# Macaron transformer layer: half-step FFNs around relative-position attention, float32

A Trainium2 kernel in raw Bass, and a series of changes to it. Each change is traced through the code, then its result is given.

The layer runs as a front phase (first FFN, projections), an attention phase over 128 head and batch units of eight 128-query tiles, and a closing phase (output projection, second FFN). In the attention phase every engine walks the same software pipeline, `rounds`, over 1024 tiles: a first round of 16 steps, a `Fori` loop, and a longer last round. Positional scores are copied out of PSUM, stored to DRAM with row pitch `PITCH` = 1025 and read back with row pitch 1024, which performs the relative shift. The vector engine then adds the content scores and finds the row extreme, the Pool engine subtracts it, the tensor engine transposes, the scalar engine exponentiates, and the tensor engine multiplies by the values in quads of four tiles. Counting semaphores order all of this, with eight-slot rings for `pos_out` and `pos_in` and pairs of buffers for the per-unit data.

## The inputs

The reference program's inputs, by name, type and shape:

~~~text
L0_attn_x: float32 [8, 1024, 256]
L0_attn_ln_g: float32 [256]
L0_attn_ln_b: float32 [256]
L0_attn_Wq: float32 [256, 256]
L0_attn_bq: float32 [256]
L0_attn_Wk: float32 [256, 256]
L0_attn_bk: float32 [256]
L0_attn_Wv: float32 [256, 256]
L0_attn_bv: float32 [256]
L0_attn_Wp: float32 [256, 256]
L0_attn_Wo: float32 [256, 256]
L0_attn_bo: float32 [256]
L0_attn_u_bias: float32 [16, 16]
L0_attn_v_bias: float32 [16, 16]
L0_ffn_weight: float32 [256, 256]
L0_ffn_aux_weight1: float32 [256, 256]
L0_ffn_aux_weight2: float32 [256, 256]
L0_ffn_bias: float32 [256]
~~~

## The kernel

This version passes the check below. Parts that the changes do not touch are left out, as marked.

~~~python
from contextlib import ExitStack
import concourse.bass as bass
from concourse import mybir
F32 = mybir.dt.float32
ALU = mybir.AluOpType
ACT = mybir.ActivationFunctionType
P = 128
B, S, D, H = 8, 1024, 256, 16
DH = D // H
C = D // P
EPS = 1e-5
SCALE = DH ** -0.5
STRIP = 32
GAPS = 4
HALF = S // 2
TILES = S // P
UNITS = H * B
NT = UNITS * TILES
BODY = 2 * TILES
LEAD = 8
READ_LAG = 4
RING = 8
PITCH = S + 1
QUAD = 4
VW = 32
GROUP = 4
ROWS = GROUP * P
GROUPS = B * S // ROWS
HEAD_RING, X1_RING, X2_RING = 3, 4, 5
X_RING = 5
BIAS_LOADS, VECTOR_LOADS = 4, 14
QK_STORES = 5 * C
def at_once(eng, sem, value):
    eng.wait_ge(sem, value)
    eng.nop(nofuse=True)
def broadcast_groups(row, n=GROUP):
    return row.unsqueeze(1).to_broadcast([P, n, D])
def row_stats(eng, src, stats):
    for t in range(GROUP):
        ins = eng.bn_stats(stats[:, t, :], src[:, t, :])
    return ins
def row_moments(eng, stats, moments):
    for t in range(GROUP):
        ins = eng.bn_aggr(moments[:, t, :], stats[:, t, :])
    return ins
def normal_rows(eng, src, moments, scale, out):
    for t in range(GROUP):
        ins = eng.tensor_scalar(out[:, t, :], src[:, t, :], moments[:, t, 0:1], scale[:, t:t + 1],
                                ALU.subtract, ALU.mult)
    return ins
def turn_rows(eng, bank0, src, ident):
    for c in range(C):
        for t in range(GROUP):
            ins = eng.transpose(bank0[:, c, t * P:(t + 1) * P], src(t, c), ident[:, :])
    return ins
def rows_times(eng, banks, xT, w):
    for t in range(GROUP):
        for c in range(C):
            ins = eng.matmul(banks[:, t // 2, (t % 2) * D:(t % 2 + 1) * D],
                             xT[:, c, t * P:(t + 1) * P], w[:, c, :], start=(c == 0), stop=(c == C - 1))
    return ins
def front_phase(nc, keep, a):
    with ExitStack() as ctx:
        def sb(name, shape, dt=F32):
            return ctx.enter_context(nc.sbuf_tensor("fr_" + name, shape, dt))
        def ring(n, name, shape, dt=F32):
            return [sb(f"{name}{k}", shape, dt) for k in range(n)]
        def sem(name):
            return ctx.enter_context(nc.semaphore("fr_" + name))
        def sems(n, name):
            return [sem(f"{name}{k}") for k in range(n)]
# ... lines 72 to 80 left out
        pos = sb("pos", [P, C, S])
        zeros = sb("zeros", [P, 2 * TILES])
        ffn_in, bias_in, vectors_in, pos_w_in, score_zero, pos_out, pos_keys_in = (
            sem(n) for n in ("ffn_in", "bias_in", "vectors_in", "pos_w_in", "score_zero", "pos_out", "pos_keys_in"))
        (qk_dealt, pos_dealt, pos_blank, w_turned, w_copied, aux_mm, aux_copied, w3_mm, w3_copied, zeroed, halved, ln_b_spread, bias_mm, bq_k_ready,
         qkv_scaled, pos_mm, pos_copied) = (
            sem(n) for n in ("qk_dealt", "pos_dealt", "pos_blank", "w_turned", "w_copied", "aux_mm", "aux_copied", "w3_mm", "w3_copied", "zeroed", "halved",
                             "ln_b_spread", "bias_mm", "bq_k_ready", "qkv_scaled", "pos_mm", "pos_copied"))
        LN_G, LN_B, BQ, BK, U, V = range(6)
# ... lines 90 to 97 left out
        ps_a, ps_b = (ctx.enter_context(nc.psum_tensor(f"fr_ps_{n}", [P, 2, 512], F32)) for n in ("a", "b"))
        ps_qk = ctx.enter_context(nc.psum_tensor("fr_ps_qk", [P, 4, 512], F32))
# ... lines 100 to 104 left out
        (turned1, zT1, ffn, biased, tanhed, x1_ready, x1_bo_ready, turned2, zT2, qk_mm, q_copied, k_copied,
         v_mm, v_copied) = (
            sem(n) for n in ("turned1", "zT1", "ffn", "biased", "tanhed", "x1_ready", "x1_bo_ready", "turned2",
                             "zT2", "qk_mm", "q_copied", "k_copied", "v_mm", "v_copied"))
        rows = a["L0_attn_x"].rearrange("b (g t p) d -> p (b g) t d", p=P, t=GROUP)
        x1_rows = a["x1"].rearrange("(g t p) d -> p g t d", p=P, t=GROUP)
        value_rows = a["values"].rearrange("(b h) p n -> b p h n", b=B)
        block = ctx.enter_context(nc.Block())
        def real(g):
            return 0 <= g < GROUPS
        def chunks(w):
            return w.rearrange("(c p) n -> p c n", p=P)
        def by_feature(v):
            return v.rearrange("(c p) -> p c", p=P)
        def dealt(w):
            return w.rearrange("p (h c d) -> p c h d", c=C, d=DH // C)
        steps = range(-4, GROUPS + 1)
        @block.sync
        def _(sp):
            def load(g):
                sp.dma_start(x[g % X_RING][:, :, :], rows[:, g, :, :]).then_inc(x_in[g % X_RING], 16)
            load(0)
            for dst, src in ((w_ffn, "L0_ffn_weight"), (aux1, "L0_ffn_aux_weight1"), (aux2, "L0_ffn_aux_weight2")):
                sp.dma_start(dst[:, :, :], chunks(a[src])).then_inc(ffn_in, 16)
            load(1)
            sp.dma_start(wp_rows[:, :, :], chunks(a["L0_attn_Wp"])).then_inc(pos_w_in, 16)
# ... lines 131 to 138 left out
            for g in steps:
                if g == 0:
                    sp.wait_ge(pos_copied, 1)
                    for c in range(C):
                        sp.dma_start(a["pos_rows"][:, c * DH // C:(c + 1) * DH // C, :], pos[:, c, :])\
                            .then_inc(pos_out, 16)
                if g == 3:
                    sp.wait_ge(pos_out, 16 * C)
                    sp.wait_ge(pos_blank, 1)
                    for n in range(2):
# ... lines 149 to 185 left out
            def turn_weights():
                pe.wait_ge(ffn_in, 16 * 4)
                for k, w in enumerate((w_ffn, aux1)):
                    for c in range(C):
                        for r in range(C):
                            ins = pe.transpose(ps_qk[:, k, c * D + r * P:c * D + (r + 1) * P],
                                               w[:, r, c * P:(c + 1) * P], keep["ident"][:, :])
                ins.then_inc(w_turned, 1)
            def second_third():
                pe.wait_ge(w_copied, 1)
                for r in range(C):
                    for k in range(C):
                        ins = pe.matmul(ps_qk[:, 2, r * D:(r + 1) * D], turned_w[:, 1, k, r * P:(r + 1) * P],
                                        aux2[:, k, :], start=(k == 0), stop=(k == C - 1))
                ins.then_inc(aux_mm, 1)
# ... lines 201 to 212 left out
            def whole_ffn():
                pe.wait_ge(aux_copied, 1)
                for r in range(C):
                    for k in range(C):
                        ins = pe.matmul(ps_qk[:, 3, r * D:(r + 1) * D], turned_w[:, 0, k, r * P:(r + 1) * P],
                                        aux12[:, k, :], start=(k == 0), stop=(k == C - 1))
                ins.then_inc(w3_mm, 1)
# ... lines 220 to 282 left out
        def _(act):
            act.dma_start(keep["ident"][:, :], a["ident"]).then_inc(ffn_in, 16)
            with nc.allow_non_contiguous_dma(reason="vectors of 256 by feature"):
                act.dma_start(cols[:, LN_B, :], by_feature(a["L0_attn_ln_b"])).then_inc(bias_in, 16)
                for w, src in ((keep["wv"], "L0_attn_Wv"), (wq_rows, "L0_attn_Wq"), (wk_rows, "L0_attn_Wk")):
                    act.dma_start(w[:, :, :], chunks(a[src])).then_inc(bias_in, 16)
                act.dma_start(cols[:, LN_G, :], by_feature(a["L0_attn_ln_g"])).then_inc(vectors_in, 16)
                act.dma_start(bv_row[:, :], a["L0_attn_bv"].partition_broadcast(P)).then_inc(vectors_in, 16)
# ... lines 291 to 297 left out
            for dst, src in ((keep["b_ffn"], "L0_ffn_bias"), (keep["bo"], "L0_attn_bo")):
                act.dma_start(dst[:, :], a[src].partition_broadcast(P)).then_inc(vectors_in, 16)
            act.dma_start(keep["fold"][:, :], a["fold"]).then_inc(vectors_in, 16)
            act.wait_ge(w_turned, 1)
            act.activation(turned_w[:, :, :, :].rearrange("p k c n -> p k (c n)"), ps_qk[:, 0:2, :], ACT.Copy)\
# ... lines 303 to 345 left out
        def _(dve):
# ... lines 347 to 355 left out
            def statistics1(g):
                dve.wait_ge(x_in[g % X_RING], 16 * (g // X_RING + 1))
                row_stats(dve, x[g % X_RING], stats1[g % 2]).then_inc(stats1_ready, 1)
                at_once(dve, stats1_ready, g + 1)
                row_moments(dve, stats1[g % 2], moments1[g % 2]).then_inc(moments1_ready, 1)
                dve.wait_ge(moments1_ready, g + 1)
                dve.tensor_scalar(variance1[g % 2][:, :], moments1[g % 2][:, :, 1], EPS, None, ALU.add)\
                    .then_inc(variance1_ready, 1)
            def normalise1(g):
                dve.wait_ge(scale1_ready, g + 1)
                if real(g - 2):
                    dve.wait_ge(turned1, g - 1)
                normal_rows(dve, x[g % X_RING], moments1[g % 2], scale1[g % 2], z1[g % 2]).then_inc(z1_ready, 1)
            def add_bias(g):
                dve.wait_ge(ffn, g + 1)
                dve.tensor_tensor(act_in[g % 2][:, :, :], ps_b[:, :, :].rearrange("p a (t d) -> p (a t) d", d=D),
                                  broadcast_groups(keep["b_ffn"][:, :]), ALU.add).then_inc(biased, 1)
            def residual(g):
                dve.wait_ge(tanhed, g + 1)
                dve.scalar_tensor_tensor(x1[g % 2][:, :, :].rearrange("p t d -> p (t d)"),
                                         act_in[g % 2][:, :, :].rearrange("p t d -> p (t d)"), 0.5,
                                         x[g % X_RING][:, :, :].rearrange("p t d -> p (t d)"), ALU.mult, ALU.add)\
                    .then_inc(x1_ready, 1)
            def copy_values(g):
# ... lines 380 to 384 left out
                dve.tensor_tensor(dst[:, k * GROUP:(k + 1) * GROUP, :, :],
                                  ps_a[:, :, :].rearrange("p a (t h d) -> p (a t) h d", h=H, d=DH),
                                  broadcast_groups(keep["bv"][:, :]).rearrange("p t (h d) -> p t h d", d=DH),
                                  ALU.add).then_inc(v_copied, 1)
            def statistics2(g):
                dve.wait_ge(x1_ready, g + 1)
                row_stats(dve, x1[g % 2], stats2[g % 2]).then_inc(stats2_ready, 1)
                at_once(dve, stats2_ready, g + 1)
                row_moments(dve, stats2[g % 2], moments2[g % 2]).then_inc(moments2_ready, 1)
                dve.wait_ge(moments2_ready, g + 1)
                dve.tensor_scalar(variance2[g % 2][:, :], moments2[g % 2][:, :, 1], 1.0 + EPS, EPS * EPS, ALU.mult,
                                  ALU.add).then_inc(variance2_ready, 1)
            def add_bo(g):
                if g > 1:
                    dve.wait_ge(x1_out[g % 2], 16 * (g // 2))
                dve.tensor_tensor(x1_bo[g % 2][:, :, :], x1[g % 2][:, :, :], broadcast_groups(keep["bo"][:, :]),
                                  ALU.add).then_inc(x1_bo_ready, 1)
            def normalise2(g):
                dve.wait_ge(scale2_ready, g + 1)
                if real(g - 2):
                    dve.wait_ge(turned2, g - 1)
                normal_rows(dve, x1[g % 2], moments2[g % 2], scale2[g % 2], z2[g % 2]).then_inc(z2_ready, 1)
            def spread_ln_b():
# ... lines 408 to 410 left out
                ins.then_inc(ln_b_spread, 1)
                for w, src in (("wq", wq_rows), ("wk", wk_rows)):
                    for kk in range(C):
                        ins = dve.tensor_copy(keep[w][:, kk, :].rearrange("p (c h d) -> p c h d", c=C, h=H),
                                              dealt(src[:, kk, :]))
                ins.then_inc(qk_dealt, 1)
            def biases():
                dve.wait_ge(bias_mm, 1)
                dve.wait_ge(vectors_in, 16 * VECTOR_LOADS)
                dve.tensor_tensor(keep["bv"][:, :], ps_b[:, 0, 0:D], bv_row[:, :], ALU.add)
                dve.tensor_tensor(bq_k[:, :, :].rearrange("p i c -> p (i c)"), ps_b[:, 1, 0:4],
                                  cols[:, BQ:BK + 1, :].rearrange("p i c -> p (i c)"), ALU.add).then_inc(bq_k_ready, 1)
                dve.wait_ge(bq_k_ready, 1)
                dve.tensor_tensor(keep["b_qk"][:, 0, :], bq_k[:, 0, :], cols[:, U, :], ALU.add)
                dve.tensor_tensor(keep["b_qk"][:, 1, :], bq_k[:, 0, :], cols[:, V, :], ALU.add)
                dve.tensor_copy(keep["b_qk"][:, 2, :], bq_k[:, 1, :])
                for w in ("wq", "wk", "wv"):
# ... lines 428 to 455 left out
        def _(pool):
            pool.memset(keep["pos_keys"][P // 2:P, :], 0.0).then_inc(pos_blank, 1)
            pool.wait_ge(halved, 1)
            pool.wait_ge(pos_blank, 1)
            for g in steps:
                if real(g + 4):
                    pool.wait_ge(variance1_ready, g + 5)
                    pool.tensor_tensor(scale1[g % 2][:, :], variance1[g % 2][:, :], keep["minus_half"][:, :], ALU.pow)\
                        .then_inc(scale1_ready, 1)
                if real(g + 2):
                    pool.wait_ge(variance2_ready, g + 3)
                    pool.tensor_tensor(scale2[g % 2][:, :], variance2[g % 2][:, :], keep["minus_half"][:, :], ALU.pow)\
                        .then_inc(scale2_ready, 1)
def attention_phase(nc, keep, a):
    with ExitStack() as ctx:
        def sb(name, shape, dt=F32):
            return ctx.enter_context(nc.sbuf_tensor("at_" + name, shape, dt))
        def psum(name, shape):
            return ctx.enter_context(nc.psum_tensor("at_" + name, shape, F32))
        def sem(name):
            return ctx.enter_context(nc.semaphore("at_" + name))
        def sems(name, n):
            return [sem(f"{name}{k}") for k in range(n)]
        pos_out = sb("pos_out", [P, RING, S])
        pos_in = sb("pos_in", [P, RING, S])
        neg_max = sb("neg_max", [P, RING])
        prob = [sb(f"prob{k}", [P, TILES, QUAD * P]) for k in range(2)]
        left = [sb(f"left{k}", [P, S]) for k in range(2)]
        right = [sb(f"right{k}", [P, HALF]) for k in range(2)]
        v_in = [sb(f"v_in{k}", [P, P]) for k in range(2)]
        v_aug = [sb(f"v_aug{k}", [P, TILES, VW]) for k in range(2)]
        head_T = sb("head_T", [P, QUAD * P])
        inverse = sb("inverse", [P, QUAD])
        head = [sb(f"head{k}", [P, TILES * DH]) for k in range(2)]
        ps_pos, ps_con, ps_turn = (psum(n, [P, 2, 512]) for n in ("ps_pos", "ps_con", "ps_turn"))
        ps_pv, ps_head = psum("ps_pv", [P, 512]), psum("ps_head", [P, QUAD, P])
        written, read = sems("written", RING), sems("read", RING)
        q_in, k_in, vals_in, head_out = (sems(n, 2) for n in ("q_in", "k_in", "vals_in", "head_out"))
        first_in, p_ready = sem("first_in"), sem("p_ready")
        (pos_mm, pos_copied, con_mm, scored, shifted, turned, exped, pv_mm, pv_copied, head_mm, inverted,
         normed, v_ready, cleared, blanked) = (
            sem(n) for n in ("pos_mm", "pos_copied", "con_mm", "scored", "shifted", "turned", "exped",
                             "pv_mm", "pv_copied", "head_mm", "inverted", "normed", "v_ready", "cleared", "blanked"))
        class Tile:
            def __init__(self, r, t):
                self.r, self.t = r, t
                self.unit_in_body, self.i = t // TILES, t % TILES
                self.slot, self.side = t % RING, self.unit_in_body % 2
            def count(self, each=1, add=0):
                return self.r * (BODY * each) + (self.t * each + add)
            def rounds(self, n, add=0):
                return self.r * (16 * BODY // n) + 16 * (self.t // n + add)
            def units(self, each=1, add=0):
                return self.r * (2 * each) + (self.unit_in_body * each + add)
            def quads(self, add=0):
                return self.r * (BODY // QUAD) + (self.t // QUAD + add)
            def real(self):
                return not isinstance(self.r, int) or 0 <= self.r * BODY + self.t < NT
            def last_unit(self):
                return isinstance(self.r, int) and self.r * 2 + self.unit_in_body == UNITS - 1
            def past(self, n):
                return not isinstance(self.r, int) or self.r * BODY + self.t - n >= 0
            def unit(self):
                return self.r * 2 + self.unit_in_body
        def rounds(eng, step):
            last = NT // BODY - 1
            for t in range(BODY):
                step(0, t)
            with eng.Fori(1, last) as r:
                for t in range(BODY):
                    step(r, t)
            for t in range(BODY + 8):
                step(last, t)
        score_dram = a["scores"]
        block = ctx.enter_context(nc.Block())
        @block.sync
        def _(sp):
            def load_queries(u):
                if u.past(BODY):
                    at_once(sp, con_mm, u.units(TILES, -TILES))
                at_once(sp, pos_mm, u.units(TILES))
                rows = 2 * STRIP if u.last_unit() else P
                sp.dma_start(left[u.side][0:rows:2, :],
                             a["queries"][u.unit() + 1].rearrange("s d m -> (s d) m")[0:rows // 2, :])\
                    .then_inc(q_in[u.side], 16)
            def load_keys(u):
                if u.past(BODY):
                    at_once(sp, con_mm, u.units(TILES, -TILES))
                sp.dma_start(right[u.side][0:2 * STRIP:2, :], a["keys"][u.unit()].rearrange("n d m -> (n d) m"))\
                    .then_inc(k_in[u.side], 16)
            def load_values(u):
                if u.past(BODY):
                    at_once(sp, v_ready, u.units(1, -1))
                sp.dma_start(v_in[u.side][:, :], a["values"][u.unit(), :, :]).then_inc(vals_in[u.side], 16)
            def write(w):
                at_once(sp, pos_copied, w.count(1, 1))
                dst = score_dram[w.side, w.i * P * PITCH:(w.i + 1) * P * PITCH]
                sp.dma_start(dst.rearrange("(g u c) -> u g c", g=GAPS, c=PITCH)[:, :, 1:], pos_out[:, w.slot, :])\
                    .then_inc(written[w.slot], 16)
            def read_back(t):
                if t.i == 0:
                    at_once(sp, written[t.slot], t.rounds(RING, 1))
                if t.i + 1 < TILES:
                    n = Tile(t.r, t.t + 1)
                    at_once(sp, written[n.slot], n.rounds(RING, 1))
                if t.past(RING):
                    at_once(sp, turned, t.count(2, 2 - 2 * RING))
                src = score_dram[t.side, (t.i * P + 1) * S:(t.i * P + 1 + P) * S]
                sp.dma_start(pos_in[:, t.slot, :], src.rearrange("(g u c) -> u g c", g=GAPS, c=S))\
                    .then_inc(read[t.slot], 16)
            def store_head(t):
                at_once(sp, normed, t.units(2, 2))
                sp.dma_start(a["heads"][t.unit(), :, :].rearrange("(g u) n -> u g n", g=GAPS), head[t.side][:, :])\
                    .then_inc(head_out[t.side], 16)
            def step(r, t):
                w = Tile(r, t + LEAD)
                if w.real():
                    write(w)
                back = Tile(r, t + LEAD - READ_LAG)
                if back.real():
                    read_back(back)
                for at, load in ((0, load_queries), (1, load_keys), (2, load_values)):
                    if t % TILES == at and Tile(r, t - at + TILES).real():
                        load(Tile(r, t - at + TILES))
                done = Tile(r, t - TILES)
                if t % TILES == 5 and done.real():
                    store_head(done)
            sp.wait_ge(blanked, 1)
            sp.dma_start(left[1][2 * STRIP:P:2, :], a["queries"][0].rearrange("s d m -> (s d) m")[STRIP:2 * STRIP, :])\
                .then_inc(first_in, 16)
            load_queries(Tile(0, 0))
            load_keys(Tile(0, 0))
            load_values(Tile(0, 0))
            for w in range(LEAD):
                write(Tile(0, w))
                if w >= READ_LAG:
                    read_back(Tile(0, w - READ_LAG))
            rounds(sp, step)
            for k in range(2):
                sp.wait_ge(head_out[k], 16 * UNITS // 2)
        @block.tensor
        def _(pe):
            def strips(t, side, first, banks, signal):
                for n in range(2):
                    rows = slice(first + STRIP * n, first + STRIP * (n + 1))
                    ins = pe.matmul(banks[:, n, :], left[side][rows, t.i * P:(t.i + 1) * P],
                                    right[side][rows, :], start=True, stop=True)
                ins.then_inc(signal, 1)
            def content_room(t):
                if t.i == 0:
                    pe.wait_ge(q_in[t.side], t.r * 16 + 16)
                    pe.wait_ge(k_in[t.side], t.r * 16 + 16)
                if t.past(1):
                    pe.wait_ge(scored, t.count())
            def positional_room(t):
                if t.i == 0:
                    pe.wait_ge(p_ready, t.units(1, 1))
                if t.past(1):
                    pe.wait_ge(pos_copied, t.count())
            def turn(t):
                pe.wait_ge(shifted, t.count(1, 1))
                for n in range(2):
                    if t.past(1):
                        pe.wait_ge(exped, t.count(2, n - 1))
                    for j in range(4):
                        kt = 4 * n + j
                        ins = pe.transpose(ps_turn[:, n, j * P:(j + 1) * P],
                                           pos_in[:, t.slot, kt * P:(kt + 1) * P], keep["ident"][:, :])
                    ins.then_inc(turned, 1)
            def times_values(t, half):
                if half == 0:
                    pe.wait_ge(v_ready, t.units(1, 1))
                    pe.wait_ge(exped, t.count(2, 2 * QUAD))
                    if t.past(QUAD):
                        pe.wait_ge(pv_copied, t.quads())
                for g in range(4):
                    kt = 4 * half + g
                    ins = pe.matmul(ps_pv[VW * g:VW * (g + 1), :], v_aug[t.side][:, kt, :],
                                    prob[t.t // QUAD % 2][:, kt, :], start=(half == 0), stop=(half == 1))
                if half == 1:
                    ins.then_inc(pv_mm, 1)
            def fold(t):
                pe.wait_ge(pv_copied, t.quads(1))
                if t.past(QUAD):
                    pe.wait_ge(normed, t.quads())
                for k in range(QUAD):
                    ins = pe.matmul(ps_head[:, k, 0:VW], head_T[:, k * P:(k + 1) * P], keep["fold"][:, :],
                                    start=True, stop=True)
                ins.then_inc(head_mm, 1)
            def step(r, t):
                if Tile(r, t).real():
                    content_room(Tile(r, t))
                if Tile(r, t + LEAD).real():
                    positional_room(Tile(r, t + LEAD))
                if Tile(r, t).real():
                    strips(Tile(r, t), Tile(r, t).side, 0, ps_con, con_mm)
                if Tile(r, t + LEAD).real():
                    strips(Tile(r, t + LEAD), Tile(r, t).side, 2 * STRIP, ps_pos, pos_mm)
                if t % QUAD == 1 and Tile(r, t - 5).real():
                    times_values(Tile(r, t - 5), 0)
                if t % QUAD == 2 and Tile(r, t - 6).real():
                    times_values(Tile(r, t - 6), 1)
                if t % QUAD == 0 and Tile(r, t - 8).real():
                    fold(Tile(r, t - 8))
                if Tile(r, t - 1).real():
                    turn(Tile(r, t - 1))
            pe.wait_ge(cleared, 1)
            pe.wait_ge(first_in, 16)
            for t in range(LEAD):
                positional_room(Tile(0, t))
                strips(Tile(0, t), 1, 2 * STRIP, ps_pos, pos_mm)
            rounds(pe, step)
        @block.scalar
        def _(act):
            def copy_positional(t):
                act.wait_ge(pos_mm, t.count(1, 1))
                if t.past(RING):
                    act.wait_ge(written[t.slot], t.rounds(RING))
                act.activation(pos_out[:, t.slot, :], ps_pos[:, :, :].rearrange("p a m -> p (a m)"), ACT.Copy)\
                    .then_inc(pos_copied, 1)
            def exponentials(t):
                if t.i % QUAD == 0 and t.past(2 * QUAD):
                    act.wait_ge(pv_mm, t.quads(-1))
                for n in range(2):
                    act.wait_ge(turned, t.count(2, n + 1))
                    k = t.t % QUAD
                    act.activation(prob[t.t // QUAD % 2][:, 4 * n:4 * n + 4, k * P:(k + 1) * P],
                                   ps_turn[:, n, :].rearrange("p (j i) -> p j i", i=P), ACT.Exp)\
                        .then_inc(exped, 1)
            def step(r, t):
                if Tile(r, t + LEAD).real():
                    copy_positional(Tile(r, t + LEAD))
                if Tile(r, t - 1).real():
                    exponentials(Tile(r, t - 1))
            for t in range(LEAD):
                copy_positional(Tile(0, t))
            rounds(act, step)
        @block.vector
        def _(dve):
            def total(t):
                dve.wait_ge(con_mm, t.count(1, 1))
                dve.wait_ge(read[t.slot], t.rounds(RING, 1))
                if t.past(RING):
                    dve.wait_ge(shifted, t.count(1, 1 - RING))
                dve.nop(nofuse=True)
                dve.tensor_tensor_reduce(pos_in[:, t.slot, :], ps_con[:, :, :].rearrange("p a m -> p (a m)"),
                                         pos_in[:, t.slot, :], -SCALE, 3.0e38, ALU.add, ALU.min,
                                         neg_max[:, t.slot:t.slot + 1]).then_inc(scored, 1)
            def copy_products(t):
                dve.wait_ge(pv_mm, t.quads(1))
                if t.past(QUAD):
                    dve.wait_ge(head_mm, t.quads())
                dve.tensor_copy(head_T[:, :], ps_pv[:, :]).then_inc(pv_copied, 1)
            def normalise(t):
                dve.wait_ge(head_mm, t.quads(1))
                if t.past(QUAD):
                    dve.wait_ge(normed, t.quads())
                dve.reciprocal(inverse[:, :], ps_head[:, :, DH]).then_inc(inverted, 1)
                dve.wait_ge(inverted, t.quads(1))
                if t.i == 0 and t.past(BODY):
                    dve.wait_ge(head_out[t.side], t.r * 16 + 16 * (t.unit_in_body // 2))
                q = t.i // QUAD
                dve.tensor_tensor(head[t.side][:, :].rearrange("p (t d) -> p t d", d=DH)[:, QUAD * q:QUAD * (q + 1), :],
                                  ps_head[:, :, 0:DH], inverse[:, :].unsqueeze(2).to_broadcast([P, QUAD, DH]),
                                  ALU.mult).then_inc(normed, 1)
            def step(r, t):
                if Tile(r, t).real():
                    total(Tile(r, t))
                if t % QUAD == 3 and Tile(r, t - 7).real():
                    copy_products(Tile(r, t - 7))
                if t % QUAD == 0 and Tile(r, t - 8).real():
                    normalise(Tile(r, t - 8))
            rounds(dve, step)
        @block.gpsimd
        def _(pool):
            def less_maximum(t):
                at_once(pool, scored, t.count(1, 1))
                pool.tensor_scalar(pos_in[:, t.slot, :], pos_in[:, t.slot, :], -1.0, neg_max[:, t.slot:t.slot + 1],
                                   ALU.mult, ALU.add).then_inc(shifted, 1)
            def copy_values(t):
                pool.wait_ge(vals_in[t.side], t.r * 16 + 16 * (t.unit_in_body // 2 + 1))
                if t.past(BODY):
                    pool.wait_ge(pv_mm, t.units(2, -2))
                pool.nop(nofuse=True)
                pool.tensor_copy(v_aug[t.side][:, :, 0:DH], v_in[t.side][:, :].rearrange("p (j d) -> p j d", d=DH))\
                    .then_inc(v_ready, 1)
            def copy_pos_keys(u):
                if u.past(BODY):
                    pool.wait_ge(pos_mm, u.units(TILES, -TILES))
                    pool.wait_ge(shifted, u.count(1, 3 - 2 * TILES))
                    pool.nop(nofuse=True)
                pool.tensor_copy(right[1 - u.side][P // 2:P, :],
                                 keep["pos_keys"][P // 2:P, bass.ds(u.unit() % H * HALF, HALF)]).then_inc(p_ready, 1)
                at_once(pool, p_ready, u.units(1, 1))
            def step(r, t):
                if Tile(r, t).real():
                    less_maximum(Tile(r, t))
                    if t % TILES == 2 and Tile(r, t - 2 + 2 * TILES).real():
                        copy_pos_keys(Tile(r, t - 2 + 2 * TILES))
                    if t % TILES == 0:
                        copy_values(Tile(r, t))
            for k in range(2):
                pool.memset(left[k][:, :], 0.0)
                ins = pool.memset(right[k][:, :], 0.0)
            ins.then_inc(blanked, 1)
            pool.wait_ge(blanked, 1)
            copy_pos_keys(Tile(0, 0))
            copy_pos_keys(Tile(0, TILES))
            for k in range(2):
                pool.memset(v_aug[k][:, :, DH:DH + 1], 1.0)
                ins = pool.memset(v_aug[k][:, :, DH + 1:VW], 0.0)
            ins.then_inc(cleared, 1)
            rounds(pool, step)
def closing_phase(nc, keep, a):
    with ExitStack() as ctx:
        def ring(n, name, shape, dt=F32):
            return [ctx.enter_context(nc.sbuf_tensor(f"cl_{name}{k}", shape, dt)) for k in range(n)]
        def sem(name):
            return ctx.enter_context(nc.semaphore("cl_" + name))
        def sems(n, name):
            return [sem(f"{name}{k}") for k in range(n)]
        heads = ring(HEAD_RING, "heads", [P, H, P])
        x1_bo, x2 = ring(X1_RING, "x1_bo", [P, GROUP, D]), ring(X2_RING, "x2", [P, GROUP, D])
        z, act_in, out, by_row = (ring(2, n, [P, GROUP, D]) for n in ("z", "act_in", "out", "by_row"))
        head_T, zT = ring(2, "head_T", [P, C, ROWS]), ring(2, "zT", [P, C, ROWS])
        stats, moments = ring(2, "stats", [P, GROUP, 6]), ring(2, "moments", [P, GROUP, 2])
        scale, variance = ring(2, "scale", [P, GROUP]), ring(2, "variance", [P, GROUP])
        ps_head, ps_proj, ps_z, ps_ffn = (ctx.enter_context(nc.psum_tensor("cl_ps_" + n, [P, 2, 512], F32))
# ... lines 784 to 794 left out
        def real(g):
            return 0 <= g < GROUPS
        steps = range(-4, GROUPS + 2)
        @block.sync
        def _(sp):
            def load_heads(b):
                sp.dma_start(heads[b % HEAD_RING][:, :, :], head_rows[b]).then_inc(heads_in[b % HEAD_RING], 16)
            def load_x1(g):
                sp.dma_start(x1_bo[g % X1_RING][:, :, :], x1_rows[:, g, :, :]).then_inc(x1_in[g % X1_RING], 16)
            for b in range(HEAD_RING):
                load_heads(b)
            for g in range(X1_RING):
                load_x1(g)
            for g in steps:
                if real(g - 2):
                    sp.wait_ge(out_ready, g - 1)
                    sp.dma_start(out_rows[:, g - 2, :, :], out[g % 2][:, :, :]).then_inc(out_done[g % 2], 16)
                if real(g + 4) and g % 2 == 1 and (g + 4) // 2 + HEAD_RING < B:
                    sp.wait_ge(regrouped, g + 5)
                    load_heads((g + 4) // 2 + HEAD_RING)
                if real(g + 2) and real(g + 2 + X1_RING):
                    sp.wait_ge(x2_ready, g + 3)
                    load_x1(g + 2 + X1_RING)
            for k in range(2):
                sp.wait_ge(out_done[k], 16 * GROUPS // 2)
        @block.tensor
        def _(pe):
            for g in steps:
                if real(g + 3):
                    pe.wait_ge(regrouped, g + 4)
                    if real(g + 2):
                        pe.wait_ge(headT, g + 3)
                    turn_rows(pe, ps_head, lambda t, f: by_row[(g + 3) % 2][:, t, f * P:(f + 1) * P], keep["ident"])\
                        .then_inc(turned1, 1)
                if real(g):
                    pe.wait_ge(z_ready, g + 1)
                    if real(g - 1):
                        pe.wait_ge(zT_ready, g)
                    turn_rows(pe, ps_z, lambda t, f: z[g % 2][:, t, f * P:(f + 1) * P], keep["ident"])\
                        .then_inc(turned2, 1)
                if real(g + 2):
                    pe.wait_ge(headT, g + 3)
                    if real(g + 1):
                        pe.wait_ge(x2_ready, g + 2)
                    rows_times(pe, ps_proj, head_T[g % 2], keep["wo"]).then_inc(proj, 1)
                if real(g - 1):
                    pe.wait_ge(zT_ready, g)
                    if real(g - 2):
                        pe.wait_ge(biased, g - 1)
                    rows_times(pe, ps_ffn, zT[(g - 1) % 2], keep["w3"]).then_inc(ffn, 1)
        @block.scalar
        def _(act):
            for g in steps:
                if real(g + 3):
                    act.wait_ge(turned1, g + 4)
                    if real(g + 1):
                        act.wait_ge(proj, g + 2)
                    act.activation(head_T[(g + 3) % 2][:, :, :], ps_head[:, :, :], ACT.Copy).then_inc(headT, 1)
                if real(g - 2):
                    act.wait_ge(biased, g - 1)
                    act.activation(act_in[g % 2][:, :, :], act_in[g % 2][:, :, :], ACT.Tanh).then_inc(tanhed, 1)
                if real(g):
                    act.wait_ge(turned2, g + 1)
                    if real(g - 2):
                        act.wait_ge(ffn, g - 1)
                    act.activation(zT[g % 2][:, :, :], ps_z[:, :, :], ACT.Copy).then_inc(zT_ready, 1)
                if real(g + 4):
                    b, k = (g + 4) // 2, g % 2
                    act.wait_ge(heads_in[b % HEAD_RING], 16 * (b // HEAD_RING + 1))
                    if real(g + 2):
                        act.wait_ge(turned1, g + 3)
                    w = GROUP * DH
                    act.activation(by_row[k][:, :, :].rearrange("p t (h d) -> p t h d", d=DH),
                                   heads[b % HEAD_RING][:, :, k * w:(k + 1) * w].rearrange("p h (t d) -> p t h d", d=DH),
                                   ACT.Copy).then_inc(regrouped, 1)
        @block.vector
        def _(dve):
            def add_bias(g):
                dve.wait_ge(ffn, g + 1)
                if real(g - 2):
                    dve.wait_ge(out_ready, g - 1)
                dve.tensor_tensor(act_in[g % 2][:, :, :], ps_ffn[:, :, :].rearrange("p a (t d) -> p (a t) d", d=D),
                                  broadcast_groups(keep["b_ffn"][:, :]), ALU.add).then_inc(biased, 1)
            def normalise(g):
                dve.wait_ge(scale_ready, g + 1)
                if real(g - 2):
                    dve.wait_ge(turned2, g - 1)
                normal_rows(dve, x2[g % X2_RING], moments[g % 2], scale[g % 2], z[g % 2]).then_inc(z_ready, 1)
            def residual_out(g):
                dve.wait_ge(tanhed, g + 1)
                if real(g - 2):
                    dve.wait_ge(out_done[g % 2], 16 * (g // 2))
                dve.scalar_tensor_tensor(out[g % 2][:, :, :].rearrange("p t d -> p (t d)"),
                                         act_in[g % 2][:, :, :].rearrange("p t d -> p (t d)"), 0.5,
                                         x2[g % X2_RING][:, :, :].rearrange("p t d -> p (t d)"), ALU.mult, ALU.add)\
                    .then_inc(out_ready, 1)
            def residual(g):
                dve.wait_ge(proj, g + 1)
                dve.wait_ge(x1_in[g % X1_RING], 16 * (g // X1_RING + 1))
                if real(g - X2_RING):
                    dve.wait_ge(out_ready, g - X2_RING + 1)
                dve.tensor_tensor(x2[g % X2_RING][:, :, :], ps_proj[:, :, :].rearrange("p a (t d) -> p (a t) d", d=D),
                                  x1_bo[g % X1_RING][:, :, :], ALU.add).then_inc(x2_ready, 1)
            def statistics(g):
                dve.wait_ge(x2_ready, g + 1)
                row_stats(dve, x2[g % X2_RING], stats[g % 2]).then_inc(stats_ready, 1)
                at_once(dve, stats_ready, g + 1)
                row_moments(dve, stats[g % 2], moments[g % 2]).then_inc(moments_ready, 1)
                dve.wait_ge(moments_ready, g + 1)
                dve.tensor_scalar(variance[g % 2][:, :], moments[g % 2][:, :, 1], EPS, None, ALU.add)\
                    .then_inc(variance_ready, 1)
            for g in steps:
                if real(g - 2):
                    add_bias(g - 2)
                if real(g + 1):
                    normalise(g + 1)
                if real(g - 2):
                    residual_out(g - 2)
                if real(g + 2):
                    residual(g + 2)
                    statistics(g + 2)
        @block.gpsimd
        def _(pool):
            for g in range(GROUPS):
                pool.wait_ge(variance_ready, g + 1)
                pool.tensor_tensor(scale[g % 2][:, :], variance[g % 2][:, :], keep["minus_half"][:, :], ALU.pow)\
                    .then_inc(scale_ready, 1)
def macaron_layer(nc, a):
    def scratch(name, shape, dt=F32):
        a[name] = nc.dram_tensor("scratch_" + name, shape, dt, kind="Internal").ap()
# ... lines 925 to 931 left out
    with ExitStack() as ctx:
        def sb(name, shape, dt=F32):
            return ctx.enter_context(nc.sbuf_tensor("keep_" + name, shape, dt))
# ... lines 935 to 944 left out
_INS = ['L0_attn_x', 'L0_attn_ln_g', 'L0_attn_ln_b', 'L0_attn_Wq', 'L0_attn_bq', 'L0_attn_Wk', 'L0_attn_bk',
        'L0_attn_Wv', 'L0_attn_bv', 'L0_attn_Wp', 'L0_attn_Wo', 'L0_attn_bo', 'L0_attn_u_bias', 'L0_attn_v_bias',
        'L0_ffn_weight', 'L0_ffn_aux_weight1', 'L0_ffn_aux_weight2', 'L0_ffn_bias']
def constants():
# ... lines 949 to 954 left out
    return {"pe_T": np.ascontiguousarray(pe.T, dtype=np.float32), "ident": np.eye(P, dtype=np.float32),
            "fold": np.tile(np.eye(VW, dtype=np.float32), (P // VW, 1))}
def kernel(**inputs):
# ... lines 958 to 964 left out
    for name, x in given.items():
        arrays[f"in_{name}_dram"] = x
        args[name] = nc.dram_tensor(f"in_{name}_dram", x.shape, _mybir.dt.from_np(x.dtype), kind="ExternalInput").ap()
    args["out"] = nc.dram_tensor("out_0_dram", [B, S, D], F32, kind="ExternalOutput").ap()
# ... lines 969 to 972 left out
~~~

## The check

Each version is built for the chip and then run in the instruction-level simulator with its race detector on. The run must end, and the outputs must be finite and agree with the reference within bounds. A version can fail by a data race (a PSUM bank conflict among them), a semaphore race, a deadlock, NaN or inf, wrong values, a read of memory that it has not written, or a refusal by the build. The simulator fills memory that was never written with NaN and refuses most reads of bytes that still belong to an earlier tile.

## Change 1, to the kernel above

~~~diff
--- before.py
+++ after.py
@@ -484,11 +484,11 @@
         right = [sb(f"right{k}", [P, HALF]) for k in range(2)]
         v_in = [sb(f"v_in{k}", [P, P]) for k in range(2)]
         v_aug = [sb(f"v_aug{k}", [P, TILES, VW]) for k in range(2)]
-        head_T = sb("head_T", [P, QUAD * P])
+        head_T = sb("head_T", [P, P])
         inverse = sb("inverse", [P, QUAD])
         head = [sb(f"head{k}", [P, TILES * DH]) for k in range(2)]
         ps_pos, ps_con, ps_turn = (psum(n, [P, 2, 512]) for n in ("ps_pos", "ps_con", "ps_turn"))
-        ps_pv, ps_head = psum("ps_pv", [P, 512]), psum("ps_head", [P, QUAD, P])
+        ps_pv, ps_head = psum("ps_pv", [P, P]), psum("ps_head", [P, QUAD, VW])
         written, read = sems("written", RING), sems("read", RING)
         q_in, k_in, vals_in, head_out = (sems(n, 2) for n in ("q_in", "k_in", "vals_in", "head_out"))
         first_in, p_ready = sem("first_in"), sem("p_ready")
@@ -524,7 +524,7 @@
             with eng.Fori(1, last) as r:
                 for t in range(BODY):
                     step(r, t)
-            for t in range(BODY + 8):
+            for t in range(BODY + 12):
                 step(last, t)
         score_dram = a["scores"]
         block = ctx.enter_context(nc.Block())
@@ -578,7 +578,7 @@
                     if t % TILES == at and Tile(r, t - at + TILES).real():
                         load(Tile(r, t - at + TILES))
                 done = Tile(r, t - TILES)
-                if t % TILES == 5 and done.real():
+                if t % TILES == 7 and done.real():
                     store_head(done)
             sp.wait_ge(blanked, 1)
             sp.dma_start(left[1][2 * STRIP:P:2, :], a["queries"][0].rearrange("s d m -> (s d) m")[STRIP:2 * STRIP, :])\
@@ -622,26 +622,25 @@
                         ins = pe.transpose(ps_turn[:, n, j * P:(j + 1) * P],
                                            pos_in[:, t.slot, kt * P:(kt + 1) * P], keep["ident"][:, :])
                     ins.then_inc(turned, 1)
-            def times_values(t, half):
-                if half == 0:
+            def times_values(t, part):
+                if part == 0:
                     pe.wait_ge(v_ready, t.units(1, 1))
                     pe.wait_ge(exped, t.count(2, 2 * QUAD))
                     if t.past(QUAD):
                         pe.wait_ge(pv_copied, t.quads())
-                for g in range(4):
-                    kt = 4 * half + g
-                    ins = pe.matmul(ps_pv[VW * g:VW * (g + 1), :], v_aug[t.side][:, kt, :],
-                                    prob[t.t // QUAD % 2][:, kt, :], start=(half == 0), stop=(half == 1))
-                if half == 1:
+                for kt in range(TILES // QUAD * part, TILES // QUAD * (part + 1)):
+                    for g in range(QUAD):
+                        ins = pe.matmul(ps_pv[VW * g:VW * (g + 1), :], v_aug[t.side][:, kt, :],
+                                        prob[t.t // QUAD % 2][:, kt, g * P:(g + 1) * P],
+                                        start=(kt == 0), stop=(kt == TILES - 1))
+                if part == QUAD - 1:
                     ins.then_inc(pv_mm, 1)
-            def fold(t):
+            def turn_heads(t):
                 pe.wait_ge(pv_copied, t.quads(1))
                 if t.past(QUAD):
                     pe.wait_ge(normed, t.quads())
-                for k in range(QUAD):
-                    ins = pe.matmul(ps_head[:, k, 0:VW], head_T[:, k * P:(k + 1) * P], keep["fold"][:, :],
-                                    start=True, stop=True)
-                ins.then_inc(head_mm, 1)
+                pe.transpose(ps_head[:, :, :].rearrange("p g v -> p (g v)"), head_T[:, :], keep["ident"][:, :])\
+                    .then_inc(head_mm, 1)
             def step(r, t):
                 if Tile(r, t).real():
                     content_room(Tile(r, t))
@@ -651,14 +650,13 @@
                     strips(Tile(r, t), Tile(r, t).side, 0, ps_con, con_mm)
                 if Tile(r, t + LEAD).real():
                     strips(Tile(r, t + LEAD), Tile(r, t).side, 2 * STRIP, ps_pos, pos_mm)
-                if t % QUAD == 1 and Tile(r, t - 5).real():
-                    times_values(Tile(r, t - 5), 0)
-                if t % QUAD == 2 and Tile(r, t - 6).real():
-                    times_values(Tile(r, t - 6), 1)
-                if t % QUAD == 0 and Tile(r, t - 8).real():
-                    fold(Tile(r, t - 8))
-                if Tile(r, t - 1).real():
-                    turn(Tile(r, t - 1))
+                part = (t - 6) % QUAD
+                if Tile(r, t - 6 - part).real():
+                    times_values(Tile(r, t - 6 - part), part)
+                if part == 0 and Tile(r, t - 10).real():
+                    turn_heads(Tile(r, t - 10))
+                if Tile(r, t - 2).real():
+                    turn(Tile(r, t - 2))
             pe.wait_ge(cleared, 1)
             pe.wait_ge(first_in, 16)
             for t in range(LEAD):
@@ -685,8 +683,8 @@
             def step(r, t):
                 if Tile(r, t + LEAD).real():
                     copy_positional(Tile(r, t + LEAD))
-                if Tile(r, t - 1).real():
-                    exponentials(Tile(r, t - 1))
+                if Tile(r, t - 2).real():
+                    exponentials(Tile(r, t - 2))
             for t in range(LEAD):
                 copy_positional(Tile(0, t))
             rounds(act, step)
@@ -719,12 +717,12 @@
                                   ps_head[:, :, 0:DH], inverse[:, :].unsqueeze(2).to_broadcast([P, QUAD, DH]),
                                   ALU.mult).then_inc(normed, 1)
             def step(r, t):
+                if t % QUAD == 2 and Tile(r, t - 10).real():
+                    copy_products(Tile(r, t - 10))
+                if t % QUAD == 3 and Tile(r, t - 11).real():
+                    normalise(Tile(r, t - 11))
                 if Tile(r, t).real():
                     total(Tile(r, t))
-                if t % QUAD == 3 and Tile(r, t - 7).real():
-                    copy_products(Tile(r, t - 7))
-                if t % QUAD == 0 and Tile(r, t - 8).real():
-                    normalise(Tile(r, t - 8))
             rounds(dve, step)
         @block.gpsimd
         def _(pool):
~~~

The change shrinks `head_T`, `ps_pv` and `ps_head`, accumulates one query tile per partition quarter of `ps_pv`, replaces `fold` with a single transpose in `turn_heads`, and moves several stages to later steps. Two things are to be checked: whether the open accumulation groups in `ps_pv` keep their partial sums while `turn_heads` writes `ps_head`, and whether every wait in the moved stages is met by work its producer can reach.

`times_values(t, part)` runs `kt` = 2·part and 2·part + 1, and only `kt == 0` sets `start`. Tile `g` writes partitions 32g to 32g + 31, one quadrant each; the Trainium skill's page "PSUM — Partial Sum Buffer" limits a start's clearing to one bank and the quadrants written, so the four groups do not clear each other. `turn_heads` follows part 0 of the next quad with six `kt` outstanding. `ps_pos`, `ps_con` and `ps_turn` fill two banks each, and live PSUM tensors get disjoint banks, so `ps_pv` and `ps_head` take one each. The transpose leaves the partial sums alone.

For a quad starting at tile s, its last `exponentials` runs in step s+5, the parts in s+6 to s+9, `copy_products` and `turn_heads` in s+10, `normalise` in s+11. `copy_products` stands ahead of `total` and needs the `pv_mm` of s+9 and the previous quad's `head_mm` of s+6; it releases both `turn_heads` and the next part 0. In the last round s ends at 12, so `normalise` and `store_head` both fall in step 23 of 28. The quad's first `exponentials`, in s+2, needs the `pv_mm` of the quad two before, from s+1, and `turn` in step t needs the `exped` of tile t-3 from scalar step t-1. Every wait in the moved stages has a reachable producer.

Verdict: it passes the check.

Result: the version passed the check.

## Change 2, on top of change 1

~~~diff
--- before.py
+++ after.py
@@ -19,6 +19,7 @@
 BODY = 2 * TILES
 LEAD = 8
 READ_LAG = 4
+PARTS = 2
 RING = 8
 PITCH = S + 1
 QUAD = 4
@@ -504,7 +505,7 @@
             def count(self, each=1, add=0):
                 return self.r * (BODY * each) + (self.t * each + add)
             def rounds(self, n, add=0):
-                return self.r * (16 * BODY // n) + 16 * (self.t // n + add)
+                return self.r * (16 * PARTS * BODY // n) + 16 * PARTS * (self.t // n + add)
             def units(self, each=1, add=0):
                 return self.r * (2 * each) + (self.unit_in_body * each + add)
             def quads(self, add=0):
@@ -547,33 +548,44 @@
                 if u.past(BODY):
                     at_once(sp, v_ready, u.units(1, -1))
                 sp.dma_start(v_in[u.side][:, :], a["values"][u.unit(), :, :]).then_inc(vals_in[u.side], 16)
-            def write(w):
+            def part(rows, n):
+                return rows[:, n:GAPS:PARTS]
+            def may_write(w):
                 at_once(sp, pos_copied, w.count(1, 1))
+            def write(w, n):
                 dst = score_dram[w.side, w.i * P * PITCH:(w.i + 1) * P * PITCH]
-                sp.dma_start(dst.rearrange("(g u c) -> u g c", g=GAPS, c=PITCH)[:, :, 1:], pos_out[:, w.slot, :])\
+                sp.dma_start(part(dst.rearrange("(g u c) -> u g c", g=GAPS, c=PITCH)[:, :, 1:], n),
+                             pos_out[n:P:PARTS, w.slot, :])\
                     .then_inc(written[w.slot], 16)
-            def read_back(t):
+            def may_read(t):
                 if t.i == 0:
                     at_once(sp, written[t.slot], t.rounds(RING, 1))
                 if t.i + 1 < TILES:
                     n = Tile(t.r, t.t + 1)
                     at_once(sp, written[n.slot], n.rounds(RING, 1))
-                if t.past(RING):
-                    at_once(sp, turned, t.count(2, 2 - 2 * RING))
+            def read_back(t, n):
                 src = score_dram[t.side, (t.i * P + 1) * S:(t.i * P + 1 + P) * S]
-                sp.dma_start(pos_in[:, t.slot, :], src.rearrange("(g u c) -> u g c", g=GAPS, c=S))\
+                sp.dma_start(pos_in[n:P:PARTS, t.slot, :],
+                             part(src.rearrange("(g u c) -> u g c", g=GAPS, c=S), n))\
                     .then_inc(read[t.slot], 16)
+            def write_and_read(w, back):
+                if w.real():
+                    may_write(w)
+                elif back.real():
+                    at_once(sp, turned, back.count(2, 2 - 2 * RING))
+                if back.real():
+                    may_read(back)
+                for n in range(PARTS):
+                    if w.real():
+                        write(w, n)
+                    if back.real():
+                        read_back(back, n)
             def store_head(t):
                 at_once(sp, normed, t.units(2, 2))
                 sp.dma_start(a["heads"][t.unit(), :, :].rearrange("(g u) n -> u g n", g=GAPS), head[t.side][:, :])\
                     .then_inc(head_out[t.side], 16)
             def step(r, t):
-                w = Tile(r, t + LEAD)
-                if w.real():
-                    write(w)
-                back = Tile(r, t + LEAD - READ_LAG)
-                if back.real():
-                    read_back(back)
+                write_and_read(Tile(r, t + LEAD), Tile(r, t + LEAD - READ_LAG))
                 for at, load in ((0, load_queries), (1, load_keys), (2, load_values)):
                     if t % TILES == at and Tile(r, t - at + TILES).real():
                         load(Tile(r, t - at + TILES))
@@ -587,9 +599,7 @@
             load_keys(Tile(0, 0))
             load_values(Tile(0, 0))
             for w in range(LEAD):
-                write(Tile(0, w))
-                if w >= READ_LAG:
-                    read_back(Tile(0, w - READ_LAG))
+                write_and_read(Tile(0, w), Tile(0, w - READ_LAG))
             rounds(sp, step)
             for k in range(2):
                 sp.wait_ge(head_out[k], 16 * UNITS // 2)
~~~

The change splits each `write` and `read_back` into `PARTS` interleaved transfers, scales `rounds` to match, and waits on `turned` only when no write remains. Two things are to be checked: whether the `pos_copied` wait in `may_write` orders each refill of a `pos_in` slot after the `turn` that read it, and whether every wait on `written` and `read` counts all the transfers of its tile.

In step t the sync engine writes tile t+8 and refills the `pos_in` slot that tile t-4 used, so `turned` must have reached 2(t-4)+2 = 2t-6. `may_write` waits for `pos_copied` of t+9. The scalar engine copies tile t+8 in step t, behind `exponentials` of tile t-3, whose second half waits for `turned` of 2(t-3)+2 = 2t-4. The Trainium skill's page "PSUM — Partial Sum Buffer" calls the ScalarE queue strict FIFO, so the copy's signal implies that `turn`. In steps 8 to 11 of the last round no write is real, and the `elif` waits on `turned` itself.

Each tile now adds 2·16 = 32 to its slot of `written` and of `read`. A slot serves two tiles a round, and `rounds(RING, add)` gives 64r + 32(t // 8 + add). `may_read` and `total` use `add` = 1, both transfers of the tile. `copy_positional` uses 0, all earlier tiles of the slot, and it precedes the slot's next `write`, as `total` precedes the slot's next `read_back`, so counts of two tiles never mix. Every wait covers whole tiles.

Verdict: it passes the check.

Result: the version passed the check.

## Change 3, on top of change 2

~~~diff
--- before.py
+++ after.py
@@ -571,7 +571,7 @@
             def write_and_read(w, back):
                 if w.real():
                     may_write(w)
-                elif back.real():
+                else:
                     at_once(sp, turned, back.count(2, 2 - 2 * RING))
                 if back.real():
                     may_read(back)
~~~

The change makes `write_and_read` wait on `turned` in every step whose write tile is not real, whether or not its read tile is real. Two things are to be checked: whether the last `store_head` is still issued after the waits placed before it in the closing steps, and whether `turned` reaches the value that `back.count(2, 2 - 2 * RING)` gives in each of those steps.

`step` on the sync engine calls `write_and_read(Tile(r, t + LEAD), Tile(r, t + LEAD - READ_LAG))` first and `store_head` last. The head of the final unit is stored when `t % TILES == 7` and the tile t-8 is local tile 15, so in step 23 of the last round. Every wait that the new `else` places in steps 8 to 23 stands in front of it on the same queue.

In that round r is 63, and the read tile is local tile t+4. `back.count(2, 2 - 2 * RING)` is 63·32 + 2(t+4) - 14 = 2010 + 2t. `turn` increments `turned` twice per tile and is called only for real tiles, so its final total is 2·1024 = 2048. Steps 8 to 19 ask for 2026 to 2048 and pass. Step 20 asks for more than the total.

By then the tensor engine has issued every `turn`, and no other printed line adds to `turned`. The sync engine stays in step 20, three steps short of the last `store_head`, and the final `head_out` waits are never reached: a deadlock.

Verdict: it deadlocks.

Result: the version deadlocked.

~~~text
DeadlockException: Deadlock detected!
simulate(): machine quiescent with 5 timeline(s) still parked — deadlock:
  The program has branches, so an instruction said to be still to come may never run.
  Core 0: SP is stuck at I-2920 (EventSemaphore): at_turned (Sem190) is 2048 and must be >= 2050. Everything found on this core that adds to it has run; PE I-4325 (Matmult, kernel.py:632) is the last in program order.
  Core 0: PE is stuck at I-5520 (EventSemaphore, just before kernel.py:55): barrier_Pool_Activation_PE_DVE_SP_release (Sem97) is 0 and must be >= 1. PL I-5527 (EventSemaphore, just before kernel.py:928) would add 4, but comes 1 instruction after I-5526, where PL is stuck; 1 more instruction would add to it.
[cut]
~~~

## Change 4, on top of change 2

~~~diff
--- before.py
+++ after.py
@@ -505,7 +505,7 @@
             def count(self, each=1, add=0):
                 return self.r * (BODY * each) + (self.t * each + add)
             def rounds(self, n, add=0):
-                return self.r * (16 * PARTS * BODY // n) + 16 * PARTS * (self.t // n + add)
+                return self.r * (16 * BODY // n) + 16 * (self.t // n + add)
             def units(self, each=1, add=0):
                 return self.r * (2 * each) + (self.unit_in_body * each + add)
             def quads(self, add=0):
@@ -525,7 +525,7 @@
             with eng.Fori(1, last) as r:
                 for t in range(BODY):
                     step(r, t)
-            for t in range(BODY + 12):
+            for t in range(BODY + 8):
                 step(last, t)
         score_dram = a["scores"]
         block = ctx.enter_context(nc.Block())
~~~

The change removes the `PARTS` factor from `rounds` and shortens the closing loop from `BODY + 12` to `BODY + 8` steps. Two things are to be checked: whether the shortened loop still reaches the last `normalise` and `store_head`, and whether the values from `rounds` on `written` and `read` are reached only when both transfers of the tile have landed.

The last quad starts at local tile 12. `normalise(Tile(r, t - 11))` handles it in step 23, and `store_head` with `t % TILES == 7` takes local tile 15 in step 23 as well. `range(BODY + 8)` runs steps 0 to 23, so the shortened loop still contains both.

Each of the two `write(w, n)` calls adds 16 to `written[w.slot]`, so tile 0 raises slot 0 to 32. `rounds(RING, 1)` for tile 0 is now 16·(0 + 1) = 16. In the sync engine's opening loop, w = 4 makes tile 0 the read tile, and `may_read` executes `at_once(sp, written[t.slot], t.rounds(RING, 1))` with that 16 while both transfers of tile 0 may be in flight.

The Trainium skill's page "DMA: Bandwidth & Descriptors" says that a transfer's engines finish independently and add one each, and that two transfers sharing a semaphore fill each other's count. Either transfer, or a mixture, can meet the wait. `read_back` may then fetch score rows that have not landed. The wait does not name one producer: a semaphore race.

Verdict: it fails with a semaphore race.

Result: the version failed with a semaphore race.

~~~text
SemaphoreRace: SP (I-2377) waits for semaphore $159 at_written0 >= 16, which can be met by SP (I-2360) (incremented it to 16) and also by SP (I-2361) (incremented it to 32): on hardware the wait may pass after either.
~~~

## Change 5, to the kernel above

~~~diff
--- before.py
+++ after.py
@@ -685,8 +685,8 @@
             def step(r, t):
                 if Tile(r, t + LEAD).real():
                     copy_positional(Tile(r, t + LEAD))
-                if Tile(r, t - 1).real():
-                    exponentials(Tile(r, t - 1))
+                if Tile(r, t - 2).real():
+                    exponentials(Tile(r, t - 2))
             for t in range(LEAD):
                 copy_positional(Tile(0, t))
             rounds(act, step)
@@ -719,12 +719,12 @@
                                   ps_head[:, :, 0:DH], inverse[:, :].unsqueeze(2).to_broadcast([P, QUAD, DH]),
                                   ALU.mult).then_inc(normed, 1)
             def step(r, t):
+                if t % QUAD == 2 and Tile(r, t - 10).real():
+                    copy_products(Tile(r, t - 10))
+                if t % QUAD == 3 and Tile(r, t - 11).real():
+                    normalise(Tile(r, t - 11))
                 if Tile(r, t).real():
                     total(Tile(r, t))
-                if t % QUAD == 3 and Tile(r, t - 7).real():
-                    copy_products(Tile(r, t - 7))
-                if t % QUAD == 0 and Tile(r, t - 8).real():
-                    normalise(Tile(r, t - 8))
             rounds(dve, step)
         @block.gpsimd
         def _(pool):
~~~

The change runs `exponentials` one step later and moves `copy_products` and `normalise` to later steps, ahead of `total`, leaving the tensor engine's schedule as it was. Two things are to be checked: whether the `exped` waits in `turn` and `times_values` are met by `exponentials` the scalar engine can reach, and whether the `pv_copied` wait in `fold` is met by a `copy_products` the vector engine can reach.

In step t the tensor engine issues both `strips` before `times_values`, `fold` and `turn(Tile(r, t - 1))`. That `turn` waits for `exped` up to 2(t-1), both halves of tile t-2. The scalar engine now produces them in step t, behind `copy_positional` of tile t+8, whose `pos_mm` has just been issued, and with `turned` of tile t-2 from step t-1. `times_values(Tile(r, t - 5), 0)` asks for 2(t-5) + 8, the same number. These waits are met.

`fold(Tile(r, t - 8))` takes the first quad in step 8 and waits for `pv_copied` of 1. The tensor engine has then issued content strips for tiles 0 to 8, so `con_mm` stops at 9. The vector engine reaches `copy_products(Tile(r, t - 10))` for that quad only in step 10, behind `total` of tile 9. That `total` waits for `con_mm` of 10, which comes from the strips of step 9, behind the blocked `fold`. The tensor engine needs the copy, and the copy stands behind a total that needs the tensor engine: a deadlock.

Verdict: it deadlocks.

Result: the version deadlocked.

~~~text
DeadlockException: Deadlock detected!
simulate(): machine quiescent with 21 timeline(s) still parked — deadlock:
  Core 0: PE waits for DVE, DVE waits for PE.
  The program has branches, so an instruction said to be still to come may never run.
  Core 0: PE is stuck at I-3085 (Matmult, kernel.py:642): at_pv_copied (Sem193) is 0 and must be >= 1. DVE I-4585 (TensorCopy, kernel.py:708) would add 1, but comes 4 instructions after I-4581, where DVE is stuck; 11 more instructions would add to it.
  Core 0: DVE is stuck at I-4581 (EventSemaphore, just before kernel.py:701): at_con_mm (Sem187) is 9 and must be >= 10. PE I-3103 (Matmult, kernel.py:601) would add 1, but comes 15 instructions after I-3085, where PE is stuck; 38 more instructions would add to it.
[cut]
~~~

## Change 6, on top of change 2

~~~diff
--- before.py
+++ after.py
@@ -693,8 +693,8 @@
             def step(r, t):
                 if Tile(r, t + LEAD).real():
                     copy_positional(Tile(r, t + LEAD))
-                if Tile(r, t - 2).real():
-                    exponentials(Tile(r, t - 2))
+                if Tile(r, t - 1).real():
+                    exponentials(Tile(r, t - 1))
             for t in range(LEAD):
                 copy_positional(Tile(0, t))
             rounds(act, step)
@@ -727,12 +727,12 @@
                                   ps_head[:, :, 0:DH], inverse[:, :].unsqueeze(2).to_broadcast([P, QUAD, DH]),
                                   ALU.mult).then_inc(normed, 1)
             def step(r, t):
-                if t % QUAD == 2 and Tile(r, t - 10).real():
-                    copy_products(Tile(r, t - 10))
-                if t % QUAD == 3 and Tile(r, t - 11).real():
-                    normalise(Tile(r, t - 11))
                 if Tile(r, t).real():
                     total(Tile(r, t))
+                if t % QUAD == 3 and Tile(r, t - 7).real():
+                    copy_products(Tile(r, t - 7))
+                if t % QUAD == 0 and Tile(r, t - 8).real():
+                    normalise(Tile(r, t - 8))
             rounds(dve, step)
         @block.gpsimd
         def _(pool):
~~~

The change runs `exponentials` one step earlier and moves `copy_products` and `normalise` to earlier steps, after `total`, leaving the tensor engine's schedule as it was. Two things are to be checked: whether the `pv_mm` wait in `copy_products` can be met before the tensor engine needs a later `scored`, and whether the `turned` and `pv_mm` waits in `exponentials` can be met before the tensor engine needs later scalar work.

The tensor engine runs part 3 of the first quad, the one that increments `pv_mm`, in step 9. `copy_products(Tile(r, t - 7))` for that quad now stands in vector step 7, behind `total` of tile 7, and waits for `pv_mm` of 1. `scored` is then 8, and `total` of tile 8 stands behind the copy. Tensor step 8 needs `scored` of 8 and passes. Step 9 begins with `content_room`, which waits for `scored` of 9, ahead of `times_values` part 3. The tensor engine waits for `total` of tile 8, which is behind a copy waiting for part 3.

The scalar engine's `exponentials` of tile t-1 in step t waits for a `turn` in tensor step t+1. That step needs `pos_copied` of t+9, which `copy_positional` has signalled earlier in scalar step t. The `pv_mm` wait for a quad starting at tile s falls in scalar step s+1, and the part 3 it needs falls in tensor step s+1, which needs scalar work only up to step s. This side closes no circle; the vector and tensor engines deadlock.

Verdict: it deadlocks.

Result: the version deadlocked.

~~~text
DeadlockException: Deadlock detected!
simulate(): machine quiescent with 8 timeline(s) still parked — deadlock:
  Core 0: PE waits for DVE, DVE waits for PE.
  The program has branches, so an instruction said to be still to come may never run.
  Core 0: PE is stuck at I-3097 (EventSemaphore, just before kernel.py:611): at_scored (Sem188) is 8 and must be >= 9. DVE I-6925 (ISA, kernel.py:709) would add 1, but comes 4 instructions after I-4829, where DVE is stuck; 39 more instructions would add to it.
  Core 0: DVE is stuck at I-4829 (TensorCopy, kernel.py:716): at_pv_mm (Sem192) is 0 and must be >= 1. PE I-3109 (Matmult, kernel.py:643) would add 1, but comes 12 instructions after I-3097, where PE is stuck; 11 more instructions would add to it.
[cut]
~~~
